# A change to a kernel

A Trainium2 kernel in raw Bass for eight cores. Each change is traced through the code before it is run; then its result is given, and at the end why.

## The inputs

From the reference program:

~~~python
kernel_name = 'mk_sandwich_d1_jaxref_4096_2bb5d5'
def setup_inputs(seed: int = 0):
    np.random.seed(seed)
    _w = jnp.asarray
    def _L0_attn_setup():
        import jax, jax.numpy as jnp
        import numpy as np
        B, S, HID = (1, 2048, 4096)
        H, HK, D = (32, 8, 128)
        L = D // 4
        key = jax.random.key(seed)
        ks = jax.random.split(key, 7)
        s = 0.02
        return {'hidden_states': jax.random.normal(ks[0], (B, S, HID), jnp.float32), 'Wq': jax.random.normal(ks[1], (H * D, HID), jnp.float32) * s, 'Wk_down': jax.random.normal(ks[2], (HK * L, HID), jnp.float32) * s, 'Wv_down': jax.random.normal(ks[3], (HK * L, HID), jnp.float32) * s, 'Wk_up': jax.random.normal(ks[4], (HK * D, HK * L), jnp.float32) * s, 'Wv_up': jax.random.normal(ks[5], (HK * D, HK * L), jnp.float32) * s, 'Wo': jax.random.normal(ks[6], (HID, H * D), jnp.float32) * s}
    _L0_attn_in = _L0_attn_setup()
    def _L0_ffn_setup():
        import jax, jax.numpy as jnp
        import numpy as np
        R = 16
        NUM_EXPERTS = 8
        TOP_K = 2
        LORA_ALPHA = 32
        SCALING = LORA_ALPHA / R
        key = jax.random.key(seed)
        ks = jax.random.split(key, 6)
        d_in, d_out = (4096, 4096)
        x = jax.random.normal(ks[0], (4, 2048, d_in), dtype=jnp.float32)
        W_base = jax.random.normal(ks[1], (d_out, d_in), dtype=jnp.float32) * 0.02
        b_base = jax.random.normal(ks[2], (d_out,), dtype=jnp.float32) * 0.02
        W_router = jax.random.normal(ks[3], (NUM_EXPERTS, d_in), dtype=jnp.float32) * 0.01
        A = jax.random.normal(ks[4], (NUM_EXPERTS, R, d_in), dtype=jnp.float32) * 0.02
        B = jax.random.normal(ks[5], (NUM_EXPERTS, d_out, R), dtype=jnp.float32) * 0.02
        return {'x': x, 'W_base': W_base, 'b_base': b_base, 'W_router': W_router, 'A': A, 'B': B}
    _L0_ffn_in = _L0_ffn_setup()
    _d = {
        "L0_attn_hidden_states": _L0_attn_in["hidden_states"],
        "L0_attn_Wq": _L0_attn_in["Wq"],
        "L0_attn_Wk_down": _L0_attn_in["Wk_down"],
        "L0_attn_Wv_down": _L0_attn_in["Wv_down"],
        "L0_attn_Wk_up": _L0_attn_in["Wk_up"],
        "L0_attn_Wv_up": _L0_attn_in["Wv_up"],
        "L0_attn_Wo": _L0_attn_in["Wo"],
        "L0_ffn_W_base": _L0_ffn_in["W_base"],
        "L0_ffn_b_base": _L0_ffn_in["b_base"],
        "L0_ffn_W_router": _L0_ffn_in["W_router"],
        "L0_ffn_A": _L0_ffn_in["A"],
        "L0_ffn_B": _L0_ffn_in["B"],
    }
    _x0 = _d["L0_attn_hidden_states"]
    _d["L0_attn_hidden_states"] = jax.random.normal(jax.random.fold_in(jax.random.key(seed), 1), (4, 2048, 4096), dtype=_x0.dtype)
    del _x0
    return _d
~~~

## The kernel

This version passes the check below. Parts that the changes do not touch are left out, as marked.

~~~python
import numpy as np
import ml_dtypes
import concourse.bass as bass
import concourse.mybir as mybir
from concourse.bass_utils import run_bass_kernel_spmd
from contextlib import ExitStack
F32 = mybir.dt.float32
BF16 = mybir.dt.bfloat16
I32 = mybir.dt.int32
AF = mybir.ActivationFunctionType
ALU = mybir.AluOpType
AX = mybir.AxisListType
AP = bass.AP
NPBF = ml_dtypes.bfloat16
D = 4096
S = 2048
HK, H, DH = 8, 32, 128
EPS = 1e-5
ISQ = float(1.0 / np.sqrt(128.0))
NSLOT = 12
KV0, KVS, KVC = 4096, 4112, 37120
class Sem:
    def __init__(self, handle):
        self.h, self.n = handle, 0
class Queue:
    def __init__(self, sem):
        self.sem, self.jobs, self.passed = sem, [], {}
    def _waits(self, tokens):
        need = {}
        for tok in tokens:
            if tok is not None and self.passed.get(tok[0], 0) < tok[1]:
                self.passed[tok[0]] = tok[1]
                need[tok[0]] = tok[1]
        return list(need.items())
    def do(self, fn, *after, tell=True):
        waits = self._waits(after)
        if tell:
            self.sem.n += 1
        self.jobs.append((waits, fn, (self.sem, 1) if tell else None))
        return (self.sem, self.sem.n) if tell else None
    def dma(self, fn, sem, *after):
        waits = self._waits(after)
        sem.n += 16
        self.jobs.append((waits, fn, (sem, 16)))
        return (sem, sem.n)
    def wait(self, *after):
        self.jobs.append((self._waits(after), None, None))
    def emit(self, eng):
        for waits, fn, sig in self.jobs:
            for sem, val in waits:
                eng.wait_ge(sem.h, val)
            if fn is not None:
                ins = fn(eng)
                if sig is not None:
                    ins.then_inc(sig[0].h, sig[1])
def head_units():
    units = []
    for half in range(2):
        for i in range(4 * half + 4):
            q0 = 512 * half + max(0, i - 4 * half) * 128
            n = 512 * (half + 1) - q0
            diag = i >= 4 * half
            if n > 256:
                units.append((half, [(i, 0, q0, n, 0, diag)]))
                units.append((half, [(i, 1, q0, n, 0, diag)]))
            else:
                units.append((half, [(i, 0, q0, n, 0, diag), (i, 1, q0, n, n, diag)]))
    return units
class Program:
    def __init__(self):
        nc = bass.Bass("TRN2", target_bir_lowering=False)
        self.nc = nc
        self.stack = ExitStack()
        ext = lambda n, s, d=F32, k="ExternalInput": nc.dram_tensor(n, s, d, kind=k).ap()
        self.xt_h = ext("xt", [32, 128, 2048])
        self.xq_h = ext("xq", [1024, D])
        self.wkv_h = ext("wkv", [8, 128, 2048])
        self.wku_h = ext("wkuv", [2, 128, 2048])
        self.wq_h = ext("wq", [64, 128, 2048])
        self.wo_h = ext("wo", [64, 128, 2048])
        self.wb_h = ext("wb", [64, 128, 2048])
        self.wra_h = ext("wra", [128, 32 * 136])
        self.bt_h = ext("bt", [128, D])
        self.bb_h = ext("bb", [D])
        self.id_h = ext("cst_ident", [128, 128], BF16)
        self.msk_h = ext("cst_mask", [128, 256], BF16)
        self.out_h = ext("out", [1024, D], F32, "ExternalOutput")
        base = 16512
        X, K, W, M = base, base + 65536, base + 139776, base + 188928
        M2, C = M + 16384, M + 20480
        at = lambda n, cols, d, off: nc.alloc_sbuf_tensor_at(n, [128, cols], d, offset=off)
        self.XO = at("XO", 32768, BF16, X)
        self.AU = at("AU", 32768, BF16, X)
        self.FU = at("FU", 32768, BF16, X)
        self.XT = at("XT", 32768, BF16, K)
        self.WKU = at("WKU", 4096, BF16, K)
        self.SQ = at("SQ", 4096, BF16, K + 65536)
        self.KV = at("KV", KVC, BF16, K)
        self.AT = at("AT", 32768, BF16, K)
        self.X3T = at("X3T", 32768, BF16, K)
        self.WRA = at("WRA", 4352, BF16, K + 65536)
        self.RING = at("RING", 2048 * NSLOT, BF16, W)
        self.LAT = at("LAT", 8192, BF16, W + 8 * 4096)
        self.TMP = at("TMP", 2048, F32, M)
        self.QT = at("QT", 3072, BF16, M)
        self.QSQ = at("QSQ", 1024, BF16, M + 6144)
        self.RSTD = at("RSTD", 1024, F32, M + 8192)
        self.MEAN = at("MEAN", 512, F32, M + 12288)
        self.RSO = at("RSO", 512, F32, M + 14336)
        self.ON = at("ON", 1024, BF16, M + 12288)
        self.STG = at("STG", 4096, F32, M)
        self.OUT = at("OUT", 4096, F32, W)
        self.HWT = at("HWT", 1024, BF16, M + 12288)
        self.HWR = at("HWR", 512, BF16, M + 14336)
        self.SML = at("SML", 256, F32, M + 15360)
        self.MSQ = at("MSQ", 512, F32, M2)
        self.PRB = at("PRB", 2048, BF16, M2)
        self.BT = at("BT", 2048, BF16, M2)
        self.SQS = at("SQS", 1024, BF16, M2 + 2048)
        self.ID = at("ID", 128, BF16, C)
        self.MSK = at("MSK", 256, BF16, C + 256)
        self.ONE = at("ONE", 128, BF16, C + 768)
        self.BN = at("BN", 384, F32, C + 1024)
        self.ST = at("ST", 208, F32, C + 2560)
        self.PP = [self.stack.enter_context(nc.psum_tensor(f"ps{i}", [128, 1024], F32)) for i in range(4)]
        sem = lambda n: Sem(self.stack.enter_context(nc.semaphore(n)))
        self.PE, self.ACT, self.DVE, self.POOL, self.SP = (
            Queue(sem(n)) for n in ("s_pe", "s_act", "s_dve", "s_pool", "s_sp"))
        self.ring_sem = [sem(f"s_ring{i}") for i in range(NSLOT)]
        self.x_sem = [sem(f"s_x{i}") for i in range(32)]
        self.wku_sem, self.cst_sem, self.wra_sem = sem("s_wku"), sem("s_cst"), sem("s_wra")
        self.bt_sem = [sem(f"s_bt{i}") for i in range(2)]
        self.xq_sem = [sem(f"s_own{i}") for i in range(4)]
        self.out_sem = [sem(f"s_out{i}") for i in range(7)]
        self.unit = 0
        self.landed = []
        self.free = {b: () for b in range(8)}
    def bk(self, b, off=0, n=512, rows=128):
        return self.PP[b // 2][0:rows, 512 * (b % 2) + off:512 * (b % 2) + off + n]
    def st(self, c, n=1):
        return self.ST[:, c:c + n]
    def next_unit(self, *after):
        n = self.unit
        if n >= 192:
            return
        self.unit += 1
        src = (self.wq_h, self.wo_h, self.wb_h)[n // 64][n % 64]
        slot = n % NSLOT
        self.landed.append(self.POOL.dma(
            lambda e: e.dma_start(out=self.RING[:, 2048 * slot:2048 * (slot + 1)], in_=src),
            self.ring_sem[slot], *after))
    def rsqrt_steps(self, v, y, t, n, *after):
        DVE = self.DVE
        V, Y, T = self.st(v, n), self.st(y, n), self.st(t, n)
        a = DVE.do(lambda e: e.tensor_scalar(out=V, in0=V, scalar1=EPS, scalar2=None, op0=ALU.add), *after)
        a = DVE.do(lambda e: e.tensor_scalar(out=Y.bitcast(I32), in0=V.bitcast(I32), scalar1=-0.5,
                                             scalar2=float(0x5F3759DF), op0=ALU.mult, op1=ALU.add), a)
        for _ in range(2):
            a = DVE.do(lambda e: e.tensor_tensor(out=T, in0=Y, in1=Y, op=ALU.mult), a)
            a = DVE.do(lambda e: e.tensor_tensor(out=T, in0=T, in1=V, op=ALU.mult), a)
            a = DVE.do(lambda e: e.tensor_scalar(out=T, in0=T, scalar1=-0.5, scalar2=1.5, op0=ALU.mult, op1=ALU.add), a)
            a = DVE.do(lambda e: e.tensor_tensor(out=Y, in0=Y, in1=T, op=ALU.mult), a)
        return a
    def consts(self):
        SP, DVE = self.SP, self.DVE
        SP.dma(lambda e: e.dma_start(out=self.ID[:], in_=self.id_h[:]), self.cst_sem)
        self.cst = SP.dma(lambda e: e.dma_start(out=self.MSK[:], in_=self.msk_h[:]), self.cst_sem)
        self.ones = DVE.do(lambda e: e.memset(self.ONE[:], 1.0))
        DVE.do(lambda e: e.memset(self.st(0), EPS))
        self.eps = DVE.do(lambda e: e.memset(self.st(1), 1.0))
    def phase_a(self):
        PE, ACT, DVE, POOL = self.PE, self.ACT, self.DVE, self.POOL
        wkv_tok, x_tok, issued = [], {}, []
        def pace():
            return issued[-8] if len(issued) >= 8 else None
        def load_wkv(q):
            wkv_tok.append(POOL.dma(
                lambda e: e.dma_start(out=self.RING[:, 2048 * q:2048 * (q + 1)], in_=self.wkv_h[q]),
                self.ring_sem[q], pace()))
            issued.append(wkv_tok[-1])
        def x_place(s, q):
            t = self.XO if s < 2 else self.XT
            return t, 16384 * (s % 2) + 2048 * q
        def load_x(s, q):
            t, off = x_place(s, q)
            x_tok[s, q] = POOL.dma(lambda e: e.dma_start(out=t[:, off:off + 2048], in_=self.xt_h[8 * s + q]),
                                   self.x_sem[8 * s + q], pace())
            issued.append(x_tok[s, q])
# ... lines 189 to 192 left out
        def square(s, q):
            t, off = x_place(s, q)
            n = 8 * s + q
            half = 2048 * (n % 2)
            sq_tok[n] = ACT.do(lambda e: e.activation(out=self.SQ[:, half:half + 2048], in_=t[:, off:off + 2048],
                                                      func=AF.Square), x_tok[s, q], sq_used.get(n - 2))
        def kv_unit(s, q):
            t, off = x_place(s, q)
            order = ([(i, fc) for fc in range(4) for i in range(4)] if q == 0
                     else [(i, fc) for i in range(4) for fc in range(4)])
            for n, (i, fc) in enumerate(order):
                tok = PE.do(lambda e, i=i, fc=fc: e.matmul(
                    out=self.bk(fc), lhsT=self.RING[:, 2048 * q + 512 * i + 128 * fc:2048 * q + 512 * i + 128 * fc + 128],
                    rhs=t[:, off + 512 * i:off + 512 * (i + 1)], start=(q == 0 and i == 0), stop=(q == 7 and i == 3)),
                    wkv_tok[q], x_tok[s, q], *(self.free[fc] if q == 0 and i == 0 else ()), tell=(n == 15))
            kv_tok[s, q] = tok
        def sum_unit(s, q):
            t, off = x_place(s, q)
            b = 4 + 2 * (s % 2)
            for i in range(4):
                PE.do(lambda e, i=i: e.matmul(out=self.bk(b), lhsT=self.ONE[:], rhs=t[:, off + 512 * i:off + 512 * (i + 1)],
                                              start=(q == 0 and i == 0), stop=(q == 7 and i == 3)),
                      self.ones, *(self.free[b] if q == 0 else ()), tell=False)
        def sq_unit(s, q):
            b = 5 + 2 * (s % 2)
            n = 8 * s + q
            half = 2048 * (n % 2)
            for i in range(4):
                tok = PE.do(lambda e, i=i: e.matmul(out=self.bk(b), lhsT=self.ONE[:],
                                                    rhs=self.SQ[:, half + 512 * i:half + 512 * (i + 1)],
                                                    start=(q == 0 and i == 0), stop=(q == 7 and i == 3)),
                            sq_tok[n], *(self.free[b] if q == 0 else ()), tell=(i == 3))
            sq_used[n] = tok
            return tok
        def colsum():
            for fc in range(4):
                for ic in range(32):
                    col = 2048 * (ic // 4) + 512 * (ic % 4) + 128 * fc
                    tok = PE.do(lambda e, fc=fc, ic=ic, col=col: e.matmul(
                        out=self.bk(7, fc, 1), lhsT=self.RING[:, col:col + 128], rhs=self.ONE[:, 0:1],
                        start=(ic == 0), stop=(ic == 31)), tell=(ic == 31))
            self.negcs = DVE.do(lambda e: e.tensor_scalar(out=self.st(4, 4), in0=self.bk(7, 0, 4), scalar1=-1.0,
                                                          scalar2=None, op0=ALU.mult), tok)
            self.free[7] = (self.negcs,)
        lat_done = []
        self.centred = self.mean_used = None
        def group_end(s, st_tok):
            b = 4 + 2 * (s % 2)
            own = s < 2
            rs = self.RSTD[:, 512 * s:512 * (s + 1)] if own else self.RSO[:]
            busy = lat_done[-1] if lat_done else None
            mean = DVE.do(lambda e: e.tensor_scalar(out=self.MEAN[:], in0=self.bk(b), scalar1=1.0 / D, scalar2=None,
                                                    op0=ALU.mult), st_tok, busy, self.centred, self.mean_used)
            tmp = []
            for fc in range(4):
                tmp.append(DVE.do(lambda e, fc=fc: e.scalar_tensor_tensor(
                    out=self.TMP[:, 512 * fc:512 * (fc + 1)], in0=self.MEAN[:], scalar=self.st(4 + fc), in1=self.bk(fc),
                    op0=ALU.mult, op1=ALU.add), mean, self.negcs, busy))
                self.free[fc] = (tmp[-1],)
            msq = DVE.do(lambda e: e.tensor_tensor(out=self.MSQ[:], in0=self.MEAN[:], in1=self.MEAN[:], op=ALU.mult), mean)
            var = DVE.do(lambda e: e.scalar_tensor_tensor(out=rs, in0=self.bk(b + 1), scalar=1.0 / D, in1=self.MSQ[:],
                                                          op0=ALU.mult, op1=ALU.subtract), msq)
            self.free[b], self.free[b + 1] = (mean,), (var,)
            std = ACT.do(lambda e: e.activation(out=rs, in_=rs, func=AF.Sqrt, bias=self.st(0)), var, self.eps)
            rstd = DVE.do(lambda e: e.reciprocal(out=rs, in_=rs), std)
            for fc in range(4):
                for hp in range(2):
                    for jp in range(2):
                        rs_t, rs_off = (self.RSTD, 512 * s) if own else (self.RSO, 0)
                        row = 1024 if own else 512
                        lat = DVE.do(lambda e, fc=fc, hp=hp, jp=jp, rs_t=rs_t, rs_off=rs_off, row=row: e.tensor_tensor(
                            out=AP(self.LAT, 64 * jp * 8192 + (2 * fc + hp) * 1024 + 64 * s, [[8192, 64], [256, 4], [1, 64]]),
                            in0=AP(self.TMP, 64 * hp * 2048 + 512 * fc + jp, [[2048, 64], [2, 4], [8, 64]]),
                            in1=AP(rs_t, 64 * hp * row + rs_off + jp, [[row, 64], [2, 4], [8, 64]]),
                            op=ALU.mult), rstd, tmp[fc])
            lat_done.append(lat)
            if own:
# ... lines 270 to 277 left out
        def own_means(s):
            b = 4 + 2 * (s % 2)
            for k in range(4):
                tok = PE.do(lambda e, k=k: e.matmul(out=self.bk(b, k, 1), lhsT=self.MEAN[0:1, 128 * k:128 * (k + 1)],
                                                    rhs=self.ST[0:1, 1:2], start=True, stop=True),
                            self.mean_tok, self.eps, *self.free[b], tell=(k == 3))
            self.mean_used = tok
            DVE.do(lambda e: e.tensor_copy(out=self.st(144 + 4 * s, 4), in_=self.bk(b, 0, 4)), tok)
            neg = DVE.do(lambda e: e.tensor_scalar(out=self.st(64 + 4 * s, 4), in0=self.bk(b, 0, 4), scalar1=-1.0,
                                                   scalar2=None, op0=ALU.mult), tok)
            self.free[b] = (neg,)
        for s in range(4):
# ... lines 290 to 292 left out
            for q in range(8):
# ... lines 294 to 298 left out
                if q > 0:
                    sq_unit(s, q - 1)
                if q == 1 and s in (1, 2):
                    own_means(s - 1)
            tok = sq_unit(s, 7)
# ... lines 304 to 311 left out
    def q_mm(self, h, n, banks):
# ... lines 313 to 315 left out
        tok = self.PE.do(lambda e: e.matmul(out=self.bk(banks[half]), lhsT=self.RING[:, col:col + 128],
                                            rhs=self.XO[:, 16384 * half + 512 * ic:16384 * half + 512 * (ic + 1)],
                                            start=(ic == 0), stop=(ic == 31)),
                         self.landed[u], self.centred, *(self.free[banks[half]] if ic == 0 else ()),
                         tell=(ic == 31 or n == 47))
        if n in (47, 63):
            if self.unit >= NSLOT:
                self.next_unit(tok)
            else:
                self.owed.append(tok)
        if ic == 31:
            sl = 1024 * (h % 3) + 512 * half
            ev = self.DVE.do(lambda e: e.tensor_tensor(
                out=self.QT[:, sl:sl + 512], in0=self.bk(banks[half]), in1=self.RSTD[:, 512 * half:512 * (half + 1)],
                op=ALU.mult), tok, self.lat, self.rstd_own, self.q_used.get(h - 3))
            self.free[banks[half]] = (ev,)
            self.q_ev[h, half] = ev
    def square(self, src, *after):
        sl = self.qsq_n % 2
        self.qsq_n += 1
        tok = self.ACT.do(lambda e: e.activation(out=self.QSQ[:, 512 * sl:512 * (sl + 1)], in_=src, func=AF.Square),
                          self.qsq_used[sl], self.lat, *after)
        return sl, tok
    def norm(self, sq, b, col):
        sl, sq_tok = sq
        tok = self.PE.do(lambda e: e.matmul(out=self.bk(b), lhsT=self.ONE[:], rhs=self.QSQ[:, 512 * sl:512 * (sl + 1)],
                                            start=True, stop=True), sq_tok, *self.free[b])
        self.qsq_used[sl] = tok
        got = self.DVE.do(lambda e: e.reduce_max(out=self.st(col), in_=self.bk(b), axis=AX.X), tok, self.bound_done)
        self.free[b] = (got,)
        return got
    def key_max(self, g, tok):
        c = 8 + 4 * (g % 2)
        self.kmax = self.DVE.do(lambda e: e.reduce_max(out=self.st(20 + g % 2), in_=self.st(c, 4), axis=AX.X), tok)
    def bound(self, h, tok):
        q, b = 200 + 2 * (h % 3), 24 + h % 3
        a = self.DVE.do(lambda e: e.scalar_tensor_tensor(out=self.st(28), in0=self.st(q), scalar=self.st(q + 1),
                                                         in1=self.st(20 + (h // 4) % 2), op0=ALU.max, op1=ALU.mult),
                        tok, self.kmax, self.bound_done)
        a = self.DVE.do(lambda e: e.tensor_scalar(out=self.ST[:, 29:30].bitcast(I32), in0=self.ST[:, 28:29].bitcast(I32),
                                                  scalar1=0.5, scalar2=float(0x1FBD1DF5), op0=ALU.mult, op1=ALU.add), a)
        self.bound_tok[h] = self.bound_done = self.DVE.do(lambda e: e.tensor_scalar(
            out=self.st(b), in0=self.st(29), scalar1=-1.05 * ISQ, scalar2=None, op0=ALU.mult), a,
            self.exp_tok.get(20 * (h - 3) + 19))
    def q_src(self, h, half):
        off = 1024 * (h % 3) + 512 * half
        return self.QT[:, off:off + 512]
    def k_src(self, g, r):
        off = KV0 + KVS * g + 512 * r
        return self.KV[:, off:off + 512]
    def up(self):
        PE, ACT, DVE = self.PE, self.ACT, self.DVE
# ... lines 368 to 372 left out
        def evict(dst, b, tok):
            q = (ACT, DVE)[count[0] % 2]
            if q is ACT:
                done = ACT.do(lambda e: e.activation(out=dst, in_=b, func=AF.Copy), tok)
            else:
                done = DVE.do(lambda e: e.tensor_copy(out=dst, in_=b), tok)
            return done
        def key_tile(g, pr):
            b = banks[count[0] % 4]
            for jj in range(2):
                tok = PE.do(lambda e, jj=jj: e.matmul(
                    out=self.bk(b), lhsT=self.WKU[:, 1024 * jj + 128 * g:1024 * jj + 128 * (g + 1)],
                    rhs=AP(self.LAT, 2048 * pr + 256 * jj, [[8192, 128], [1024, 2], [1, 256]]),
                    start=(jj == 0), stop=(jj == 1)), self.lat, self.wku_tok, *self.free[b], tell=(jj == 1))
            self.k_tok[g, pr] = evict(self.k_src(g, pr), self.bk(b), tok)
            self.free[b] = (self.k_tok[g, pr],)
            count[0] += 1
# ... lines 390 to 426 left out
    PVB = (2, 2, 2, 3, 3, 3, 6, 6)
    PVO = (0, 129, 258, 0, 129, 258, 0, 129)
    def phase_b(self):
        PE, ACT, DVE = self.PE, self.ACT, self.DVE
# ... lines 431 to 438 left out
        NU = len(units)
# ... lines 440 to 490 left out
        def normalise(h, n, tok):
            b, b0, nb = ((2, 0, 3), (3, 3, 3), (6, 6, 2))[n]
            ps, po = self.PP[b // 2], 512 * (b % 2)
            r = DVE.do(lambda e: e.reciprocal(out=self.st(180 + b0, nb), in_=AP(ps, po + 128, [[1024, 128], [129, nb]])),
                       tok, on_tok.get((h - 1, n)))
            on_tok[h, n] = DVE.do(lambda e: e.tensor_tensor(
                out=AP(self.ON, 128 * b0, [[1024, 128], [128, nb], [1, 128]]),
                in0=AP(ps, po, [[1024, 128], [129, nb], [1, 128]]),
                in1=AP(self.ST, 180 + b0, [[208, 128], [1, nb], [0, 128]]), op=ALU.mult), r, turned.get((h - 1, n)))
            self.free[b] = (on_tok[h, n],)
        def turn(h, n):
            b0, nb = ((0, 3), (3, 3), (6, 2))[n]
            for k in range(nb):
                c = 128 * (b0 + k)
                tok = PE.do(lambda e, k=k, c=c: e.matmul(out=self.bk(7, 128 * k, 128), lhsT=self.ON[:, c:c + 128], rhs=self.ID[:],
                                                         start=True, stop=True),
                            on_tok[h, n], self.cst, *self.free[7], tell=(k == nb - 1))
            turned[h, n] = tok
            c = 1024 * h + 128 * b0
            at_tok[h, n] = DVE.do(lambda e: e.tensor_copy(out=self.AT[:, c:c + 128 * nb], in_=self.bk(7, 0, 128 * nb)), tok)
            self.free[7] = (at_tok[h, n],)
        self.turn, self.turned = turn, turned
        sq = {}
        for J in range(32 * NU + 2):
            h, u = divmod(J, NU)
            if h < 32:
                scores(J)
                soft(J)
            if u == 0 and h >= 1:
                normalise(h - 1, 1, pv_tok[J - 3])
            if h < 32:
                if u == 1 and 1 <= h <= 30:
                    sq["q1"] = self.square(self.q_src(h + 1, 1), self.q_ev[h + 1, 1])
                if u == 2 and h >= 1:
                    normalise(h - 1, 2, pv_tok[J - 3])
                    turn(h - 1, 1)
                if u == 4 and h >= 1:
                    turn(h - 1, 2)
                if u == 6 and 1 <= h <= 30:
                    self.bound(h + 1, self.norm(sq["q1"], 7, 200 + 2 * ((h + 1) % 3) + 1))
                if u == 8:
                    normalise(h, 0, pv_tok[J - 3])
                if u == 10:
                    turn(h, 0)
                if u == 11 and h <= 29:
                    sq["q0"] = self.square(self.q_src(h + 2, 0), self.q_ev[h + 2, 0])
                if u == 13 and h <= 29:
                    self.norm(sq["q0"], 7, 200 + 2 * ((h + 2) % 3))
                if h < 28 and h % 4 in (1, 2):
                    g, r = h // 4 + 1, 2 * (h % 4 - 1)
                    if u == 6:
# ... lines 542 to 557 left out
        self.free[0], self.free[1] = (self.exp_tok[32 * NU - 2],), (self.exp_tok[32 * NU - 1],)
    TB = [4, 5, 0, 1, 2, 3, 6, 7]
    def load_xq(self, k, *after):
        t, c = divmod(k, 4)
        sl = 1024 * (k % 4)
        self.xq_tok[k] = self.SP.dma(lambda e: e.dma_start(out=self.STG[:, sl:sl + 1024],
                                                           in_=self.xq_h[128 * t:128 * (t + 1), 1024 * c:1024 * (c + 1)]),
                                     self.xq_sem[k % 4], *after)
    def dense(self, t, u, og, A, n0, b, *after, tell=False, start, stop):
        n = n0 + 8 * og + u
        off = 2048 * (n % NSLOT)
        def four(e):
            for c in range(4):
                a = 1024 * (4 * u + c) + 128 * t
                ins = e.matmul(out=self.bk(b), lhsT=A[:, a:a + 128], rhs=self.RING[:, off + 512 * c:off + 512 * (c + 1)],
                               start=(start and c == 0), stop=(stop and c == 3))
            return ins
        return self.PE.do(four, self.landed[n], *after, *(self.free[b] if start else ()), tell=tell)
    def phase_c(self):
        PE, ACT, DVE, SP, POOL = self.PE, self.ACT, self.DVE, self.SP, self.POOL
# ... lines 578 to 584 left out
        self.load_bt(0, self.pv_end)
        bn = {}
        def evict(t, og, b, tok):
            off = 4096 * t + 512 * og
            ev = ACT.do(lambda e: e.activation(out=self.AU[:, off:off + 512], in_=self.bk(b), func=AF.Copy), tok)
            self.free[b] = (ev,)
            c = 48 * t + 6 * og
            bn[t, og] = DVE.do(lambda e: e.bn_stats(out=self.BN[:, c:c + 6], in_=self.AU[:, off:off + 512]), ev)
        for og in range(7):
            for u in range(8):
                for t in range(8):
                    tok = self.dense(t, u, og, self.AT, 64, self.TB[t], *(self.at_tok[4 * u + 3, n] for n in range(3) if og == 0),
                                     start=(u == 0), stop=(u == 7), tell=(u == 7 or t == 7))
                    if u == 7:
                        evict(t, og, self.TB[t], tok)
                    if t == 7:
                        self.next_unit(tok)
                    if og == 0 and u == 0 and t in (3, 4):
                        self.turn(31, t - 2)
                        if t == 4:
                            self.load_xq(3, self.turned[31, 2])
        self.sqs_end = None
        self.turned_tok, self.x2_ready, self.added = {}, {}, {}
        squared, cen = {}, {}
        def stats(t):
            a = DVE.do(lambda e: e.bn_aggr(out=self.st(32 + 2 * t, 2), in_=self.BN[:, 48 * t:48 * (t + 1)]), bn[t, 7])
            cen[t] = ACT.do(lambda e: e.activation(out=self.st(80 + t), in_=self.st(33 + 2 * t), func=AF.Sqrt, bias=self.st(0)), a)
        def centre(t):
            r = DVE.do(lambda e: e.reciprocal(out=self.st(48 + t), in_=self.st(80 + t)), cen[t])
            m = DVE.do(lambda e: e.tensor_tensor(out=self.st(56 + t), in0=self.st(32 + 2 * t), in1=self.st(48 + t), op=ALU.mult), r)
            c = DVE.do(lambda e: e.tensor_tensor(out=self.st(72 + t), in0=self.st(64 + t), in1=self.st(56 + t), op=ALU.subtract), m)
            cen[t] = DVE.do(lambda e: e.tensor_scalar(
                out=self.AU[:, 4096 * t:4096 * (t + 1)], in0=self.AU[:, 4096 * t:4096 * (t + 1)], scalar1=self.st(48 + t),
                scalar2=self.st(72 + t), op0=ALU.mult, op1=ALU.add), c, bn[t, 7])
        def add(t, k):
            off, n = 4096 * t + 1024 * k, 4 * t + k
            eng = DVE if k < 2 else POOL
            x = self.added[t, k] = eng.do(lambda e: e.tensor_tensor(
                out=self.AU[:, off:off + 1024], in0=self.AU[:, off:off + 1024], in1=self.STG[:, 1024 * k:1024 * (k + 1)],
                op=ALU.add), cen[t], self.xq_tok[n])
            if t < 7:
                self.load_xq(n + 4, x)
        def squares(t):
            for k in range(4):
                off, n = 4096 * t + 1024 * k, 4 * t + k
                squared[t] = self.sqs_end = ACT.do(lambda e, off=off, n=n: e.activation(
                    out=self.SQS[:], in_=self.AU[:, off:off + 1024], func=AF.Square, accum_out=self.st(112 + n)),
                    self.added[t, k], self.pv_end, self.sqs_end)
        def rstd(t0):
            a = DVE.do(lambda e: e.reduce_sum(out=self.st(152 + t0, 4), in_=AP(self.ST, 112 + 4 * t0, [[208, 128], [4, 4], [1, 4]]),
                                              axis=AX.X), squared[t0 + 3])
            a = DVE.do(lambda e: e.tensor_scalar(out=self.st(152 + t0, 4), in0=self.st(152 + t0, 4), scalar1=1.0 / D,
                                                 scalar2=None, op0=ALU.mult), a)
            self.r2_tok[t0] = self.rsqrt_steps(152 + t0, 160 + t0, 168 + t0, 4, a)
        def turn(t, f, pair):
            b = 2 * pair
            def eight(e):
                for k in range(8):
                    off = 4096 * t + 128 * (8 * f + k)
                    ins = e.matmul(out=self.PP[pair][:, 128 * k:128 * (k + 1)], lhsT=self.AU[:, off:off + 128], rhs=self.ID[:],
                                   start=True, stop=True)
                return ins
            tok = PE.do(eight, self.added[t, f], *self.free[b], *self.free[b + 1])
            dst = AP(self.X3T, 8192 * f + 128 * t, [[32768, 128], [1024, 8], [1, 128]])
            src = AP(self.PP[pair], 0, [[1024, 128], [128, 8], [1, 128]])
            if f % 2 == 1:
                got = ACT.do(lambda e: e.activation(out=dst, in_=src, func=AF.Copy), tok)
            else:
                got = DVE.do(lambda e: e.tensor_copy(out=dst, in_=src), tok)
            self.free[b] = self.free[b + 1] = (got,)
            self.turned_tok[t, f] = got
        def step(t, u):
            if u == 0:
                stats(t)
            elif u == 2:
                centre(t)
            elif u in (3, 4):
                add(t, u - 3)
                add(t, u - 1)
            elif u == 6 and t >= 1:
                squares(t - 1)
                if t == 4:
                    rstd(0)
        self.turn2, self.step, self.squares = turn, step, squares
        for t in range(8):
            for u in range(8):
# ... lines 671 to 673 left out
                if t >= 1:
                    step(t - 1, u)
                if t >= 3 and u % 2 == 1:
                    turn(t - 3, u // 2, u // 2 % 2)
            evict(t, 7, 4 + t % 4, tok)
        self.rstd = rstd
    def load_bt(self, og, *after):
        b = 1024 * (og % 2)
        sem = self.bt_sem[og % 2]
        self.POOL.dma(lambda e: e.dma_start(out=self.BT[:, b:b + 512], in_=self.bt_h[:, 512 * og:512 * (og + 1)]), sem, *after)
        self.bt_tok[og] = self.POOL.dma(lambda e: e.dma_start(out=self.BT[:, b + 512:b + 1024],
                                                              in_=AP(self.bb_h.tensor, 512 * og, [[0, 128], [1, 512]])), sem, *after)
    TD = [4, 5, 6, 7, 0, 1, 2, 3]
    def phase_d(self):
        PE, ACT, DVE, SP, POOL = self.PE, self.ACT, self.DVE, self.SP, self.POOL
        routed, hw_ready, hwt = {}, {}, {}
        bn, loraed = {}, {}
        place = lambda t, b0: (b0 + t % 4 // 2, 136 * (t % 2))
        def router(t, b0):
            b, off = place(t, b0)
            def mms(e):
                for ic in range(32):
                    ins = e.matmul(out=self.bk(b, off, 136), lhsT=self.X3T[:, 1024 * ic + 128 * t:1024 * ic + 128 * (t + 1)],
                                   rhs=self.WRA[:, 136 * ic:136 * (ic + 1)], start=(ic == 0), stop=(ic == 31))
                return ins
            routed[t] = self.router_end = PE.do(mms, *(self.turned_tok[t, f] for f in range(4)), self.wra_tok, *self.free[b])
        def experts(t0, b0):
            L = 32 * t0
            lg, mx, ex, cw = (AP(self.SML, L + 32 * k, [[256, 128], [8, 4], [1, 8]]) for k in range(4))
            top = lambda n: AP(self.SML, L + 32 + n, [[256, 128], [8, 4], [0, 8]])
            for t in range(t0, t0 + 4):
                b, off = place(t, b0)
                a = DVE.do(lambda e, t=t, b=b, off=off: e.tensor_scalar(
                    out=self.SML[:, L + 8 * (t - t0):L + 8 * (t - t0) + 8], in0=self.bk(b, off, 8), scalar1=self.st(160 + t),
                    scalar2=None, op0=ALU.mult), routed[t0 + 3], self.r2_tok[t0], self.added[7, 3])
            for t in range(t0, t0 + 4):
                m = DVE.do(lambda e, t=t: e.max(out=self.SML[:, L + 32 + 8 * (t - t0):L + 40 + 8 * (t - t0)],
                                                in_=self.SML[:, L + 8 * (t - t0):L + 8 * (t - t0) + 8]), a)
            d = DVE.do(lambda e: e.tensor_tensor(out=ex, in0=lg, in1=top(0), op=ALU.subtract), m)
            x = ACT.do(lambda e: e.activation(out=ex, in_=ex, func=AF.Exp), d)
            g = DVE.do(lambda e: e.tensor_tensor(out=cw, in0=lg, in1=top(1), op=ALU.is_ge), m)
            c = DVE.do(lambda e: e.tensor_tensor(out=cw, in0=cw, in1=ex, op=ALU.mult), g, x)
            a = DVE.do(lambda e: e.reduce_sum(out=self.st(176 + t0, 4), in_=cw, axis=AX.X), c)
            a = DVE.do(lambda e: e.reciprocal(out=self.st(184 + t0, 4), in_=self.st(176 + t0, 4)), a)
            a = DVE.do(lambda e: e.scalar_tensor_tensor(out=cw, in0=cw, scalar=2.0, in1=AP(self.ST, 184 + t0, [[208, 128], [1, 4], [0, 8]]),
                                                        op0=ALU.mult, op1=ALU.mult), a)
            for t in range(t0, t0 + 4):
                b, off = place(t, b0)
                hw_ready[t] = DVE.do(lambda e, t=t, b=b, off=off: e.tensor_tensor(
                    out=AP(self.HWR, 128 * (t % 4), [[512, 128], [16, 8], [1, 16]]),
                    in0=AP(self.PP[b // 2], 512 * (b % 2) + off + 8, [[1024, 128], [16, 8], [1, 16]]),
                    in1=AP(self.SML, L + 96 + 8 * (t - t0), [[256, 128], [1, 8], [0, 16]]), op=ALU.mult), a, hwt.get(0))
            self.free[b0] = self.free[b0 + 1] = (hw_ready[t0 + 3],)
        def hw_turn(t0, b):
            for t in range(t0, t0 + 4):
                tok = PE.do(lambda e, t=t: e.matmul(out=self.bk(b, 128 * (t - t0), 128), lhsT=self.HWR[:, 128 * (t % 4):128 * (t % 4 + 1)],
                                                    rhs=self.ID[:], start=True, stop=True), hw_ready[t0 + 3], *self.free[b])
            hwt[t0] = ACT.do(lambda e: e.activation(out=self.HWT[:, 128 * t0:128 * (t0 + 4)], in_=self.bk(b), func=AF.Copy), tok)
            self.free[b] = (hwt[t0],)
        def lora_evict(t, og, b=None):
            b = self.TD[t] if b is None else b
            bt = 1024 * (og % 2)
            tok = PE.do(lambda e: e.matmul(out=self.bk(b), lhsT=self.HWT[:, 128 * t:128 * (t + 1)],
                                           rhs=self.BT[:, bt:bt + 512], start=False, stop=True), hwt[4 * (t // 4)], self.bt_tok[og])
            off, c = 4096 * t + 512 * og, 48 * t + 6 * og
            ev = DVE.do(lambda e: e.scalar_tensor_tensor(
                out=self.FU[:, off:off + 512], in0=self.bk(b), scalar=self.st(160 + t), in1=self.BT[:, bt + 512:bt + 1024],
                op0=ALU.mult, op1=ALU.add), tok, self.bt_tok[og], self.r2_tok[4 * (t // 4)])
            self.free[b] = (ev,)
            bn[t, og] = DVE.do(lambda e: e.bn_stats(out=self.BN[:, c:c + 6], in_=self.FU[:, off:off + 512]), ev)
            loraed[og] = ev
        def block(t, u, og, tell=False):
            return self.dense(t, u, og, self.X3T, 128, self.TD[t], *(self.turned_tok[t, f] for f in range(4)),
                              start=(u == 0), stop=False, tell=tell)
        for t in range(4):
            router(t, 2)
            if t != 1:
                self.step(7, t)
        self.step(7, 4)
        self.squares(6)
        self.squares(7)
        self.load_bt(1, self.sqs_end)
        fills = {1: (5, 0), 3: (5, 1), 5: (5, 2), 7: (5, 3), 9: (6, 0), 11: (6, 1), 13: (6, 2), 15: (6, 3),
                 17: (7, 0), 19: (7, 1), 21: (7, 2), 23: (7, 3)}
        for n in range(32):
            block(n % 4, n // 4, 0)
            if n in fills:
                self.turn2(fills[n][0], fills[n][1], 0)
            if n == 24:
                experts(0, 2)
        hw_turn(0, 2)
        self.rstd(4)
        for u in range(8):
            for t in range(4, 8):
                tok = block(t, u, 0, tell=(t == 7))
            self.next_unit(tok)
            if u == 0:
                for t in range(4):
                    lora_evict(t, 0)
            if u == 2:
                for t in range(4, 8):
                    router(t, 4)
                experts(4, 4)
            if u == 6:
                hw_turn(4, 4)
        for t in range(4, 8):
            lora_evict(t, 0)
        self.load_bt(2, loraed[0])
        add_tok = {}
        for og in range(1, 7):
            for u in range(8):
                for t in range(8):
                    tok = block(t, u, og, tell=(t == 7))
                    if u == 7:
                        lora_evict(t, og)
                self.next_unit(tok)
            if og + 2 < 8:
                self.load_bt(og + 2, loraed[og])
        spare = tok
        out_tok = {}
        y_tok = {}
        def stage(n):
            k = n % 7
            return self.STG[:, 1024 * k:1024 * (k + 1)] if k < 3 else self.OUT[:, 1024 * (k - 3):1024 * (k - 2)]
        def stats(t):
            a = DVE.do(lambda e: e.bn_aggr(out=self.st(32 + 2 * t, 2), in_=self.BN[:, 48 * t:48 * (t + 1)]), bn[t, 7])
            return ACT.do(lambda e: e.activation(out=self.st(80 + t), in_=self.st(33 + 2 * t), func=AF.Sqrt, bias=self.st(0)), a)
        def shift(t, std):
            r = DVE.do(lambda e: e.reciprocal(out=self.st(48 + t), in_=self.st(80 + t)), std)
            m = DVE.do(lambda e: e.tensor_tensor(out=self.st(56 + t), in0=self.st(32 + 2 * t), in1=self.st(48 + t), op=ALU.mult), r)
            c = DVE.do(lambda e: e.tensor_tensor(out=self.st(72 + t), in0=self.st(144 + t), in1=self.st(56 + t), op=ALU.subtract), m)
            if t == 7:
                for k in range(4):
                    off = 4096 * t + 1024 * k
                    y_tok[t, k] = DVE.do(lambda e, off=off: e.tensor_scalar(
                        out=self.FU[:, off:off + 1024], in0=self.FU[:, off:off + 1024], scalar1=self.st(48 + t),
                        scalar2=self.st(72 + t), op0=ALU.mult, op1=ALU.add), c, bn[t, 7])
                return
            for hf in range(2):
                off = 4096 * t + 2048 * hf
                y_tok[t, 2 * hf] = y_tok[t, 2 * hf + 1] = ACT.do(lambda e, off=off: e.activation(
                    out=self.FU[:, off:off + 2048], in_=self.FU[:, off:off + 2048], func=AF.Identity,
                    bias=self.st(72 + t), scale=self.st(48 + t)), c, bn[t, 7])
        PAIRS = (0, 1, 3)
        def back(t, k):
            pair = PAIRS[(4 * t + k) % 3]
            b = 2 * pair
            def eight(e):
                for j in range(8):
                    c = 1024 * (8 * k + j) + 128 * t
                    ins = e.matmul(out=self.PP[pair][:, 128 * j:128 * (j + 1)], lhsT=self.X3T[:, c:c + 128], rhs=self.ID[:],
                                   start=True, stop=True)
                return ins
            return pair, PE.do(eight, *self.free[b], *self.free[b + 1])
        def add(t, k):
            n = 4 * t + k
            off, to = 4096 * t + 1024 * k, stage(n)
            pair, tok = back(t, k)
            add_tok[t, k] = DVE.do(lambda e: e.tensor_tensor(
                out=to, in0=self.FU[:, off:off + 1024], in1=self.PP[pair][:], op=ALU.add),
                y_tok[t, k], tok, out_tok.get(n - 7), spare)
            self.free[2 * pair] = self.free[2 * pair + 1] = (add_tok[t, k],)
            out_tok[n] = SP.dma(lambda e: e.dma_start(out=self.out_h[128 * t:128 * (t + 1), 1024 * k:1024 * (k + 1)], in_=to),
                                self.out_sem[n % 7], add_tok[t, k])
        for t in range(8):
            b = 4 + t % 2
            for u in range(8):
                self.dense(t, u, 7, self.X3T, 128, b, start=(u == 0), stop=False)
                if t >= 1 and u >= 4:
                    add(t - 1, u - 4)
            lora_evict(t, 7, b)
            shift(t, stats(t))
        for k in range(4):
            add(7, k)
        SP.wait(*(out_tok[n] for n in range(25, 32)))
    def build(self):
        self.bt_tok, self.r2_tok = {}, {}
        self.consts()
        self.phase_a()
        self.phase_b()
        self.phase_c()
        self.phase_d()
        with self.nc.Block() as block:
            block.tensor(self.PE.emit)
            block.scalar(self.ACT.emit)
            block.vector(self.DVE.emit)
            block.gpsimd(self.POOL.emit)
            block.sync(self.SP.emit)
        self.stack.close()
        return self.nc
def own_tokens(p):
    return np.concatenate([np.arange(128) + 128 * (2 * i + p) for i in range(8)])
def lay_weights(inputs):
    f32 = np.float32
    c = np.ascontiguousarray
    get = lambda n: np.asarray(inputs[n], f32)
    g = {}
    wk = get("L0_attn_Wk_down").reshape(8, 32, D)
    wv = get("L0_attn_Wv_down").reshape(8, 32, D)
    wkv = np.concatenate([wk, wv], axis=1).reshape(512, D)
    g["wkv"] = c(wkv.T.reshape(8, 4, 128, 512).transpose(0, 2, 1, 3)).reshape(8, 128, 2048)
    ku = get("L0_attn_Wk_up").T.reshape(2, 128, 1024).transpose(1, 0, 2).reshape(128, 2048)
    vu = get("L0_attn_Wv_up").T.reshape(2, 128, 1024).transpose(1, 0, 2).reshape(128, 2048)
    g["wkuv"] = c(np.stack([ku, vu]))
    wq = get("L0_attn_Wq").reshape(32, 128, 2, 16, 128)
    g["wq"] = c(wq.transpose(0, 2, 4, 3, 1)).reshape(64, 128, 2048)
    for name, key in (("wo", "L0_attn_Wo"), ("wb", "L0_ffn_W_base")):
        wo = get(key).reshape(8, 512, 8, 4, 128)
        g[name] = c(wo.transpose(0, 2, 4, 3, 1)).reshape(64, 128, 2048)
    ra = np.concatenate([get("L0_ffn_W_router"), get("L0_ffn_A").reshape(128, D)], axis=0)
    g["wra"] = c(ra.reshape(136, 32, 128).transpose(2, 1, 0)).reshape(128, 32 * 136)
    g["bt"] = c(get("L0_ffn_B").transpose(0, 2, 1).reshape(128, D))
    g["bb"] = c(get("L0_ffn_b_base"))
    g["cst_ident"] = np.eye(128, dtype=NPBF)
    return g
def make_mask(p):
    c = np.arange(128)
    q = 128 * p + np.arange(128)
    out = []
    for par in (p, 1 - p):
        row = 32 * (c // 16) + 16 * par + c % 16
        out.append((row[:, None] <= q[None, :]).astype(NPBF))
    return np.concatenate(out, axis=1)
def make_in_maps(inputs):
# ... lines 898 to 911 left out
def kernel(**inputs):
    in_maps = make_in_maps(inputs)
    nc = Program().build()
    res = run_bass_kernel_spmd(nc, in_maps, core_ids=list(range(8)))
    out = np.empty((4, S, D), np.float32)
    for core in range(8):
        b, p = core // 2, core % 2
        out[b, own_tokens(p)] = res.results[core]["out"]
    return out
~~~

## The check

Each version is built for the chip and then run in the instruction-level simulator with its race detector on. The run must end, and the outputs must be finite and agree with the reference within bounds. A version can fail by a data race, a semaphore race, a deadlock, NaN or inf, wrong values, a read of memory that it has not written, or a refusal by the build. The simulator fills memory that was never written with NaN and refuses most reads of bytes that still belong to an earlier tile. The race detector takes semaphore waits and drains, with what follows from them, as order. Queue order serves between TensorE's matmuls and transposes, except in the row-tile case below; on another engine it does not order a compute instruction's write after an earlier compute instruction's read, whatever the distance. It also counts as data races, when nothing orders them, two engines on one PSUM bank and 32-partition quadrant, reads included; two matmuls from different row tiles of one tiling mode into one bank and quadrant; and two Pool instructions in which different Q7 cores both read or both write the same 16 partitions, the cores being counted from each operand's start partition. A wait on an engine's compute instruction covers its earlier compute instructions. Most reads of SBUF or PSUM bytes last written under another tensor's name are refused, padding included.

## Change 1, to the kernel above

~~~diff
--- before.py
+++ after.py
@@ -99,6 +99,7 @@
         self.AT = at("AT", 32768, BF16, K)
         self.X3T = at("X3T", 32768, BF16, K)
         self.WRA = at("WRA", 4352, BF16, K + 65536)
+        self.XK = at("XK", 4096, BF16, K + 65536)
         self.RING = at("RING", 2048 * NSLOT, BF16, W)
         self.LAT = at("LAT", 8192, BF16, W + 8 * 4096)
         self.TMP = at("TMP", 2048, F32, M)
@@ -774,6 +775,8 @@
                 for t in range(4, 8):
                     router(t, 4)
                 experts(4, 4)
+                self.kept = DVE.do(lambda e: e.tensor_copy(out=self.XK[:], in_=self.FU[:, 4096 * 7:4096 * 8]),
+                                   self.router_end, *(self.added[7, k] for k in range(4)))
             if u == 6:
                 hw_turn(4, 4)
         for t in range(4, 8):
@@ -803,11 +806,17 @@
             m = DVE.do(lambda e: e.tensor_tensor(out=self.st(56 + t), in0=self.st(32 + 2 * t), in1=self.st(48 + t), op=ALU.mult), r)
             c = DVE.do(lambda e: e.tensor_tensor(out=self.st(72 + t), in0=self.st(144 + t), in1=self.st(56 + t), op=ALU.subtract), m)
             if t == 7:
-                for k in range(4):
+                for k in (2, 3):
+                    off = 4096 * t + 1024 * k
+                    y_tok[t, k] = ACT.do(lambda e, off=off: e.activation(
+                        out=self.FU[:, off:off + 1024], in_=self.FU[:, off:off + 1024], func=AF.Identity,
+                        bias=self.st(72 + t), scale=self.st(48 + t)), c, bn[t, 7])
+                for k in (0, 1):
                     off = 4096 * t + 1024 * k
                     y_tok[t, k] = DVE.do(lambda e, off=off: e.tensor_scalar(
                         out=self.FU[:, off:off + 1024], in0=self.FU[:, off:off + 1024], scalar1=self.st(48 + t),
                         scalar2=self.st(72 + t), op0=ALU.mult, op1=ALU.add), c, bn[t, 7])
+                    add(t, k)
                 return
             for hf in range(2):
                 off = 4096 * t + 2048 * hf
@@ -828,22 +837,36 @@
         def add(t, k):
             n = 4 * t + k
             off, to = 4096 * t + 1024 * k, stage(n)
-            pair, tok = back(t, k)
-            add_tok[t, k] = DVE.do(lambda e: e.tensor_tensor(
-                out=to, in0=self.FU[:, off:off + 1024], in1=self.PP[pair][:], op=ALU.add),
-                y_tok[t, k], tok, out_tok.get(n - 7), spare)
-            self.free[2 * pair] = self.free[2 * pair + 1] = (add_tok[t, k],)
+            if t == 7:
+                add_tok[t, k] = DVE.do(lambda e: e.tensor_tensor(
+                    out=to, in0=self.FU[:, off:off + 1024], in1=self.XK[:, 1024 * k:1024 * (k + 1)], op=ALU.add),
+                    y_tok[t, k], self.kept, out_tok.get(n - 7), spare)
+            else:
+                pair, tok = back(t, k)
+                add_tok[t, k] = DVE.do(lambda e: e.tensor_tensor(
+                    out=to, in0=self.FU[:, off:off + 1024], in1=self.PP[pair][:], op=ALU.add),
+                    y_tok[t, k], tok, out_tok.get(n - 7), spare)
+                self.free[2 * pair] = self.free[2 * pair + 1] = (add_tok[t, k],)
             out_tok[n] = SP.dma(lambda e: e.dma_start(out=self.out_h[128 * t:128 * (t + 1), 1024 * k:1024 * (k + 1)], in_=to),
                                 self.out_sem[n % 7], add_tok[t, k])
         for t in range(8):
             b = 4 + t % 2
             for u in range(8):
                 self.dense(t, u, 7, self.X3T, 128, b, start=(u == 0), stop=False)
-                if t >= 1 and u >= 4:
-                    add(t - 1, u - 4)
+                if u == 1 and t >= 2:
+                    add(t - 2, 2)
+                if u == 1 and t >= 1:
+                    shift(t - 1, std)
+                if u == 2 and t >= 2:
+                    add(t - 2, 3)
+                if t == 7 and u >= 4:
+                    add(6, u - 4)
+                elif t >= 1 and u in (4, 6):
+                    add(t - 1, u // 2 - 2)
             lora_evict(t, 7, b)
-            shift(t, stats(t))
-        for k in range(4):
+            std = stats(t)
+        shift(7, std)
+        for k in (2, 3):
             add(7, k)
         SP.wait(*(out_tok[n] for n in range(25, 32)))
     def build(self):
~~~

### Trace

1. Hunks.
- Hunk 1: new SBUF tensor XK, 4096 bf16 columns at K+65536, the same offset as WRA and SQ.
- Hunk 2: at og 0, u == 2, a DVE tensor_copy XK <- FU[:, 28672:32768], token `self.kept`, waits router_end and added[7, 0..3].
- Hunk 3: shift(7) does k = 2, 3 on ACT (Identity) and k = 0, 1 on DVE, each followed by add(7, k).
- Hunk 4: add(7, k) takes in1 from XK, not from back(). The tail loop defers shift(t-1) to u == 1 of trip t and respreads the add calls. This touches PP[0], PP[1], PP[3], free[], stage slots, out_sem[n % 7], out_tok and ST columns 32..87.

2. Space. XK is 8192 bytes, K+65536 to K+73728. W = base+139776 = K+74240. XK ends 512 bytes short of RING and lies inside WRA's 8704 bytes. Nothing grows.

3. Can XK's write race with readers of WRA? The router matmuls read `rhs=self.WRA`. The copy waits on `self.router_end`, just set by router(7, 4), the last router call, and a wait on that PE instruction covers the earlier ones. experts(4, 4) also waited routed[7] on DVE. The earlier users are SQ in phase A and KV (37120 columns = 74240 bytes, so it spans this range) in phase B. Both precede the WRA load, which router waited for through wra_tok. No router call follows, so WRA is not read after XK overwrites it. Closed.

4. Who writes the bytes the copy reads, and under what name? The copy reads `self.FU[:, 4096 * 7:4096 * 8]`, bytes X+57344 to X+65536. AU and FU are separate tensors, both allocated `at(..., 32768, BF16, X)`. The last writers of these bytes are in phase_c, and all use the name AU:
- evict writes `out=self.AU[:, off:off + 512]`.
- centre(7) writes `out=self.AU[:, 4096 * t:...]`.
- add(7, k) writes `out=self.AU[:, off:off + 1024]`, called through step(7, 3) for k = 0, 2 and step(7, 4) for k = 1, 3.

Writers under FU before the tail loop: lora_evict `out=self.FU[:, off:off + 512]`, off = 4096t + 512og. Before the copy only `lora_evict(t, 0)` for t = 0..3 has been queued (u == 0), covering FU offsets 0, 4096, 8192 and 12288, 512 wide each. lora_evict(7, 0) is queued after the u loop, later on the same DVE queue. At the copy, every byte of FU[28672:32768] was therefore last written as AU. The check refuses most reads of "SBUF or PSUM bytes last written under another tensor's name". In the unchanged printed code each FU read (bn_stats, shift, add) follows an FU write of the same columns, so this is the first cross-name read on FU. The bytes would hold the right values, but the read is refused. This happens on every schedule.

5. Ordering of the copy's read. added[7, 0], added[7, 1] are DVE tokens and added[7, 2], added[7, 3] are POOL tokens. All four exist by then and are waited on, so RAW is covered. WAR: lora_evict(7, 0) writes FU[28672:29184] on DVE after the copy, and queue order does not order that write. Its waits are tok (PE), bt_tok[0] and r2_tok[4], the last a DVE token older than kept.
- tok waits hwt[4], which is ACT after the hw_turn(4, 4) matmuls, which wait hw_ready[7]. hw_ready[7] is queued before kept.
- lora_evict(4, 0) comes first, and its `bn[4, 0]` waits `ev`, a DVE token later than kept. A wait on an engine's compute instruction covers its earlier compute instructions, so the DVE has passed kept before lora_evict(7, 0).

That line closes the WAR for this and all later og.

6. Tail loop, order of adds.
- t=0: no adds; std = stats(0).
- t=1: u1 shift(0); u4 add(0,0); u6 add(0,1).
- t=2: u1 add(0,2), shift(1); u2 add(0,3); u4 add(1,0); u6 add(1,1).
- t=6: add(4,2), shift(5), add(4,3), add(5,0), add(5,1).
- t=7: add(5,2), shift(6), add(5,3), then add(6,0..3) at u4..7.
- End: shift(7) gives add(7,0), add(7,1), then add(7,2), add(7,3).

n runs 0..31 in increasing order, each once. `out_tok.get(n - 7)` exists at every n >= 7. Each y_tok[t, k] is set before its add, including y_tok[7, 2] and y_tok[7, 3], which the ACT loop sets first.

7. Is `std` the right token? shift(t-1, std) at u == 1 uses the std assigned at the end of trip t-1, and stats(t) reassigns it only at the end of trip t. Columns 32+2t, 48+t, 56+t, 72+t and 80+t are per t, so the deferral shares no scratch between tiles.

8. Semaphores. out_sem[n % 7]: DMA n waits add_tok, whose add waited out_tok[n-7], so one DMA per semaphore is in flight. Slot 0 runs 16, 32, 48, 64, 80 for n = 0, 7, 14, 21, 28. The final wait covers n = 25..31, one per slot. No new semaphore and no ambiguous count.

9. PSUM. dense uses banks 4 and 5 (PP[2]). back uses pairs 0, 1, 3, that is banks 0-1, 2-3, 6-7, and waits free[b] and free[b+1], which each add resets. Removing back(7, k) removes only PE matmuls with their free waits, and no later user of those pairs remains. Bank 4 + t % 2 waits free from lora_evict(t-2, 7). No bank is shared by two engines without a wait.

10. Stage slots on RING. OUT covers RING slots 0..3 (16384 bytes). og 7 uses units 184..191, slots 4..11, since 184 mod 12 = 4. Slots 0..3 last held units 180..183, read in og 6, and `spare` is still waited on in both branches of add. STG slots k < 3 span M to M+12288, below HWT at M+12288. These are clear.

11. shift(7) split. ACT writes FU[30720:32768] and DVE writes FU[28672:30720], which are disjoint. Both wait c and bn[7, 7], which covers the bn_stats reads. add(7, k) reads two SBUF bf16 inputs starting at partition 0 and writes f32, legal on DVE. XK is written under its own name before this read, ordered by `self.kept`.

12. Deadlock? All tokens refer to instructions queued earlier in Python order, so no cycle can form. The build has no new illegal operand.

13. Weighing. The races, the semaphores and the rescheduled tail all close on printed lines. The one fault is step 4: the new copy reads FU[28672:32768] while those bytes were last written under the name AU. It is certain on every schedule and comes early in phase_d, before any other changed code runs. The forecast is a refused read of memory that still holds another tensor's data.

Verdict before the run: it reads memory that it has not written, or goes out of bounds (chance of passing: 5 in 100).

### Result

The version read memory that it had not written, or went out of bounds.

~~~text
RuntimeError: Attempt to read data for sbuf tensor FU_45 (id: 8) accessed memory that's potentially conflicting with
  - AU_44 (line 91, 
~~~

## Trying a fix

Step 4 found this fault: `FU_45` in the message is the copy's input, and `AU_44`, cut after "line 91", is the name that last wrote those bytes. The repair must read columns 28672 to 32768 through `self.AU`; the printed reads of `XK` need no mending.

~~~diff
--- before.py
+++ after.py
@@ -776,5 +776,5 @@
                     router(t, 4)
                 experts(4, 4)
-                self.kept = DVE.do(lambda e: e.tensor_copy(out=self.XK[:], in_=self.FU[:, 4096 * 7:4096 * 8]),
+                self.kept = DVE.do(lambda e: e.tensor_copy(out=self.XK[:], in_=self.AU[:, 4096 * 7:4096 * 8]),
                                    self.router_end, *(self.added[7, k] for k in range(4)))
             if u == 6:
~~~

The four `added[7, k]` writes left exactly these columns under `AU`, and only tiles 0 to 3 have been written through `FU` by then, so the read matches its writer. Bytes and waits stay the same. The remaining risk is a second fault in the rescheduled tail, which the early refusal kept from running; its token order, `out_sem` counts and PSUM banks hold on recount, so a pass is likely. Chance of passing: 91 in 100.

The patched version passed the check.

The pass confirms the copy as the refused reader, since only its input name changed. The patch only quiets the check: address, order and work stay the same, nothing of the change is given up, and the patched version was not run on a chip. No other printed place needs mending. "The repair must read" is too strong: one tensor in place of `AU` and `FU` would also give reader and writer one name, though that was not run.

## Why change 1 failed

The deciding rule is the check's: most reads of SBUF or PSUM bytes last written under another tensor's name are refused, this copy's among them, even where both tensors have one address. Before the change, `lora_evict` protected the printed FU reads, because it wrote the same columns as FU first. The code settles that only the checker objects: the address is the same, and the waits on `self.added[7, k]` already order the read.

The trace in hindsight. Step 4 decided it: it found the last writer of the copied columns and applied the naming rule. Step 3 rested on left-out lines without marking them: "Both precede the WRA load" concerns a load that is not printed. The patched version keeps XK at K+65536 and passed, which settles that doubt for the simulator. For the same reason step 13 is false where it says that the races "all close on printed lines". The trace named no second fault, and none showed. Step 5's closure of the write-after-read by `lora_evict(7, 0)` is borne out too: the patched version adds no wait there.

To carry over. When a change adds a read of bytes that more than one named tensor covers, find the last writer of those exact bytes and read under that writer's name, or give both uses one tensor. Then check that the next write to those bytes, under whichever name, is ordered after the new read.
